# A change to a kernel

A Trainium2 kernel in raw Bass. Each change is traced through the code before it is run; then its result is given, and at the end why.

## The inputs

From the reference program:

~~~python
kernel_name = 'mk_decoder_postln_d4_seqx_r8_c3b6ec'
~~~

The reference program's inputs, by name, type and shape:

~~~text
x: float32 [8, 128, 256]
ctx_1024: float32 [8, 128, 128]
fside_BxSx2_0: float32 [8, 128, 2]
mask_BxS2_bf1: bool [8, 128]
L0_attn_Win: float32 [12320, 256]
L0_attn_Wout: float32 [256, 2048]
L0_attn_A_log: float32 [32]
L0_attn_dt_bias: float32 [32]
L0_attn_conv_w_x: float32 [32, 64, 4]
L0_attn_conv_w_b: float32 [32, 128, 4]
L0_attn_conv_w_c: float32 [32, 128, 4]
L0_xattn_Wq: float32 [256, 256]
L0_xattn_Wkv: float32 [128, 512]
L0_xattn_Wout: float32 [256, 256]
L0_xattn_bout: float32 [256]
L0_ffn_Wr: float32 [256, 8]
L0_ffn_br: float32 [8]
L0_ffn_Wd: float32 [8, 256, 16]
L0_ffn_bd: float32 [8, 16]
L0_ffn_Wu: float32 [8, 16, 256]
L0_ffn_bu: float32 [8, 256]
L1_attn_W_x: float32 [96, 256]
L1_attn_W_dt: float32 [256, 64]
L1_attn_b_dt: float32 [256]
L1_attn_A_log: float32 [256, 16]
L1_attn_D: float32 [256]
L1_xattn_Wq: float32 [256, 256]
L1_xattn_bq: float32 [256]
L1_xattn_Wk: float32 [128, 256]
L1_xattn_bk: float32 [256]
L1_xattn_Wv: float32 [128, 256]
L1_xattn_bv: float32 [256]
L1_xattn_Wkv_dca: float32 [128, 512]
L1_xattn_bkv_dca: float32 [512]
L1_xattn_qn_w: float32 [16]
L1_xattn_qn_b: float32 [16]
L1_xattn_kn_w: float32 [16]
L1_xattn_kn_b: float32 [16]
L1_xattn_kn_dca_w: float32 [16]
L1_xattn_kn_dca_b: float32 [16]
L1_xattn_Wo: float32 [256, 256]
L1_xattn_bo: float32 [256]
L1_ffn_w1: float32 [704, 256]
L1_ffn_w2: float32 [256, 704]
L1_ffn_w3: float32 [704, 256]
L2_attn_Wq: float32 [256, 256]
L2_attn_bq: float32 [256]
L2_attn_Wk: float32 [256, 256]
L2_attn_bk: float32 [256]
L2_attn_Wv: float32 [256, 256]
L2_attn_bv: float32 [256]
L2_attn_Wo: float32 [256, 256]
L2_attn_bo: float32 [256]
L2_xattn_Wq: float32 [256, 2048]
L2_xattn_Wk: float32 [128, 1024]
L2_xattn_Wv: float32 [128, 1024]
L2_xattn_Wo: float32 [2048, 256]
L2_ffn_weight: float32 [256, 256]
L2_ffn_scale: float32 [256]
L2_ffn_expert_masks: float32 [32, 256, 256]
L2_ffn_router_w: float32 [32, 256]
L3_attn_Wq: float32 [256, 256]
L3_attn_Wk: float32 [256, 256]
L3_attn_Wv: float32 [256, 256]
L3_attn_Wo: float32 [256, 256]
L3_xattn_Wq: float32 [256, 256]
L3_xattn_Wkv: float32 [128, 512]
L3_xattn_Wout: float32 [256, 256]
L3_xattn_bout: float32 [256]
L3_ffn_w_gate: float32 [704, 256]
L3_ffn_w_up: float32 [704, 256]
L3_ffn_w_down: float32 [256, 704]
L3_ffn_up_reorder_index: int32 [256]
L3_ffn_down_reorder_index: int32 [704]
~~~

## The kernel

This version passes the check below. Parts that the changes do not touch are left out, as marked.

~~~python
from collections import namedtuple
from contextlib import ExitStack
import numpy as np
import concourse.bass as bass
from concourse import mybir
F32 = mybir.dt.float32
F32R = mybir.dt.float32r
BF16 = mybir.dt.bfloat16
F16 = mybir.dt.float16
I32 = mybir.dt.int32
U16 = mybir.dt.uint16
ALU = mybir.AluOpType
ACT = mybir.ActivationFunctionType
AX = mybir.AxisListType
P = 128
B = 8
D = 256
DC = D // P
# ... lines 19 to 22 left out
HID = 704
# ... lines 24 to 28 left out
        self.sem = ctx.enter_context(nc.semaphore(name))
        self.base = 0
        self.here = 0
    def up(self, trips=1):
        self.here += trips
        return self.sem
    def at(self, n):
        return n + (self.base + CREDIT + 1)
# ... lines 37 to 41 left out
        self.sem = ctx.enter_context(nc.semaphore(name))
        self.n = 0
        self.loop = None
    def then(self, eng, ins):
        self.n += 1
        ins.then_inc(self.sem, 1)
        eng.wait_ge(self.sem, self.n if self.loop is None else self.loop + self.n)
    def enter(self, i, per_trip):
        self.before, self.per_trip = self.n, per_trip
# ... lines 51 to 76 left out
def pack_rope_attention(i, pre):
    wq, wkv = i[pre + "Wq"], i[pre + "Wkv"]
    wk, wv = wkv[:, :D], wkv[:, D:]
# ... lines 80 to 90 left out
def pack(i, name):
# ... lines 92 to 101 left out
    if name == "L1_xattn":
        H, hd = 16, 16
        heads = lambda a: a.reshape(-1, H, 2 * hd)
# ... lines 105 to 121 left out
        E, _, R = i[pre + "Wd"].shape
# ... lines 123 to 147 left out
    wx, wz, wb, wc, _ = np.split(w, np.cumsum([SSM_H * 64, SSM_H * 64, SSM_H * P, SSM_H * P]))
# ... lines 149 to 159 left out
def constants():
# ... lines 161 to 168 left out
    return [("ident", np.eye(P, dtype=f)), ("head8", head(8)), ("head16", head(16)), ("angle", angle),
# ... lines 170 to 173 left out
            ("ones", np.ones((P, P), f)), ("within8", (p[:, None] % 32 // 8 == np.arange(4)[None]).astype(f)),
# ... lines 175 to 182 left out
CONST16 = {"ident": (0, P), "ones": (P, P), "after_row": (2 * P, 4 * P), "before_row": (6 * P, 4 * P)}
def layout(parts):
    at, out = 0, {}
    for name, a in parts:
        out[name] = (at, a.shape[1])
        at += a.shape[1]
    return out, at
def joined(parts):
    return np.ascontiguousarray(np.concatenate([a if a.shape[0] == P else padded(a) for _, a in parts], axis=1))
ARENA = (4608, 10240)
# ... lines 193 to 199 stand in the diff
    "state_ready", "read_ready", "added", "mask_loaded0", "mask_loaded1", "mask_loaded2", "mask_loaded3",
    "expert_ready", "product_ready", "product_taken", "weights0", "weights1", "split_ready", "raw_ready", "tap_ready",
    "conv_ready", "conv_silu", "x_turned", "dtx_ready", "z_psum", "z_ready", "pair_ready", "decay_psum",
    "decays_ready", "cb_psum", "mixed_ready", "y_part", "y_copied", "square_ready", "gated_ready", "squares_summed",
    "sums_ready", "sums_used", "wq_ready", "wT_psum", "wT_ready", "spread_ready",
    "masked_ready", "limits_ready", "limitsT_psum", "limitsT_ready", "exponents_ready", "values_spread",
    "read_psum", "read_copied", "read_turned",
)
class Program:
    def __init__(self, nc, dram, layouts, out, ctx):
        self.nc, self.dram, self.layouts, self.out = nc, dram, layouts, out
        sb = lambda name, shape, dt=F32: ctx.enter_context(nc.sbuf_tensor(name, shape, dt))
        self.psum = ctx.enter_context(nc.psum_tensor("psum", [P, 8 * 512], F32))
        self.bank = [self.psum[:, n * 512:(n + 1) * 512] for n in range(8)]
        self.X = sb("X", [P, B, D])
# ... lines 215 to 224 left out
        self.dve_chain = Chain(nc, ctx, "dve_chain")
# ... lines 226 to 228 left out
    def c(self, name):
        at, n = self.layouts["const"][0][name]
        return self.const[:, at:at + n]
    def c16(self, name):
        at, n = CONST16[name]
        return self.const16[:, at:at + n]
    def w(self, name):
        at, n = self.layouts[SUBLAYERS[self.sub]][0][name]
        return self.arena[self.sub % 2][:, at:at + n]
# ... lines 238 to 251 left out
    def _(sync):
        for sig in p.signals.values():
            sync.sem_inc(sig.sem, CREDIT)
def load_inputs(p, x, const):
# ... lines 256 to 258 left out
    with nc.Block(no_gpsimd_drain=True) as block:
        @block.sync
        def _(sync):
            sync.dma_start(p.const[:, :], const).then_inc(s.const_loaded.up(16), 16)
            for half in range(2):
                four = slice(4 * half, 4 * half + 4)
                sync.dma_start(p.X[:, four, :], x[:, four, :]).then_inc(x_loaded[half].up(16), 16)
            n = p.layouts[SUBLAYERS[0]][1]
            sync.dma_start(p.arena[0][:, late:n], p.dram[SUBLAYERS[0]][:, late:n]).then_inc(s.first_loaded.up(16), 16)
            p.first_total = s.first_loaded.at(15)
        @block.vector
        def _(dve):
            for n, v in enumerate((1e-5, 1e-6, np.pi / 2)):
                nc.vector.memset(p.tiny[:, n:n + 1], float(v))
            dve.wait_ge(s.const_loaded.sem, s.const_loaded.at(15))
            nc.vector.tensor_copy(p.c16("ident"), p.c("ident"))
            nc.vector.tensor_copy(p.c16("ones"), p.c("ones"))
# ... lines 276 to 281 left out
        def _(pe):
            pe.wait_ge(s.const_loaded.sem, s.const_loaded.at(15))
            for b in range(B):
                if b % 4 == 0:
                    pe.wait_ge(x_loaded[b // 4].sem, x_loaded[b // 4].at(15))
                for c in range(DC):
                    ins = nc.tensor.transpose(p.bank[b // 2][:, (b % 2 * DC + c) * P:(b % 2 * DC + c + 1) * P],
                                              p.X[:, b, c * P:(c + 1) * P], p.c("ident"))
                if b % 2:
                    ins.then_inc(s.xT_psum.up(), 1)
        @block.scalar
        def _(act):
            for j in range(B // 2):
                act.wait_ge(s.xT_psum.sem, s.xT_psum.at(j))
                xT_out(nc.scalar.copy, p, j, p.bank[j])
    p.close()
def xT_out(copy, p, j, bank):
    dst = p.XT[:, :, 2 * j * P:(2 * j + 2) * P].rearrange("p c (b t) -> p b c t", b=2)
    return copy(dst, bank[:, :].rearrange("p (b c t) -> p b c t", b=2, c=DC))
def hold_clock(p, bank, times):
    for _ in range(times):
        p.nc.tensor.matmul(bank[:, :], p.c16("ident"), p.c16("after_row"), start=True, stop=True)
def epilogue(p, O=None, y=None, bias=None, last=False):
    nc, s, bank = p.nc, p.s, p.bank
    with ExitStack() as ctx, nc.Block(no_gpsimd_drain=True) as block:
# ... lines 307 to 309 left out
        moments = sb("moments", [P, B, 2])
# ... lines 311 to 315 left out
        src = p.X if added is None else added
        @block.sync
        def _(sync):
            if p.weights_total is not None:
                sync.wait_ge(s.weights_loaded.sem, p.weights_total)
            if last:
                for j in range(J):
                    sync.wait_ge(s.x_ready.sem, s.x_ready.at(j))
                    sync.wait_ge(s.x_odd_ready.sem, s.x_odd_ready.at(j))
                    sync.dma_start(p.out[:, 2 * j:2 * j + 2, :], p.X[:, 2 * j:2 * j + 2, :]).then_inc(s.stored.up(16), 16)
                sync.wait_ge(s.stored.sem, s.stored.at(s.stored.here - 1))
        @block.tensor
        def _(pe):
            def turn_O(j):
# ... lines 330 to 333 left out
                ins.then_inc(s.oT_psum.up(), 1)
            def products(j):
                if O is not None:
                    pe.wait_ge(s.oT_ready.sem, s.oT_ready.at(j))
# ... lines 338 to 345 left out
            def turn_x(j):
# ... lines 347 to 353 left out
                ins.then_inc(s.xT_psum.up(), 1)
# ... lines 355 to 366 left out
        def _(act):
            def O_out(j):
                act.wait_ge(s.oT_psum.sem, s.oT_psum.at(j))
                nc.scalar.copy(OT[:, 2 * j:2 * j + 2, :, :].rearrange("p b c t -> p (b c t)"), bank[4 + j][:, :]
                               ).then_inc(s.oT_ready.up(), 1)
# ... lines 372 to 375 left out
            for j in range(J + 2):
                if j < J:
                    if O is not None and j + 2 < J:
                        O_out(j + 2)
                    act.wait_ge(s.moments_ready.sem, s.moments_ready.at(j))
                    nc.scalar.activation(deviation[:, 2 * j:2 * j + 2], moments[:, 2 * j:2 * j + 2, 1], ACT.Sqrt, bias=p.tiny[:, 0:1]
                                         ).then_inc(s.deviation_ready.up(), 1)
                if 1 <= j <= J:
                    b = 2 * j - 1
                    act.wait_ge(s.shift_ready.sem, s.shift_ready.at(j - 1))
                    nc.scalar.activation(p.X[:, b, :], src[:, b, :], ACT.Identity, scale=rstd[:, b:b + 1], bias=shift[:, b:b + 1]
                                         ).then_inc(s.x_odd_ready.up(), 1)
                if j >= 2 and not last:
                    act.wait_ge(s.xT_psum.sem, s.xT_psum.at(j - 2))
                    xT_out(nc.scalar.copy, p, j - 2, bank[4 + j - 2])
        @block.vector
        def _(dve):
            then = lambda ins: p.dve_chain.then(dve, ins)
            for j in range(J + 1):
                if j < J:
                    two = slice(2 * j, 2 * j + 2)
# ... lines 397 to 407 left out
                if j:
                    two, b = slice(2 * j - 2, 2 * j), 2 * j - 2
# ... lines 410 to 417 left out
        def _(pool):
            if bias is not None:
                both = bias.rearrange("p (o n) -> p o n", o=1).broadcast_to([P, 2, D])
                for j in range(J):
                    nc.gpsimd.tensor_tensor(p.X[:, 2 * j:2 * j + 2, :], p.X[:, 2 * j:2 * j + 2, :], both, ALU.add
                                            ).then_inc(s.bias_added.up(), 1)
# ... lines 424 to 429 left out
        for kind, _, eng in kinds:
# ... lines 431 to 440 left out
def value_columns(V, heads, hd, parts=1):
    return V[:, :, :heads * parts * (hd + 1)].rearrange("p b (h k n) -> p b h k n", h=heads, k=parts)
def project(p, QT, KT, V, rope, cross, scale, biased, heads):
    nc, s, bank = p.nc, p.s, p.bank
# ... lines 445 to 453 left out
    with ExitStack() as ctx, nc.Block(no_gpsimd_drain=True) as block:
        turned = ctx.enter_context(nc.sbuf_tensor(f"turned_{p.sub}", [P, 2, 512], F32))
        hd = D // heads
        by_head = value_columns(V, heads, hd)
        values = lambda j: by_head[:, 2 * j:2 * j + 2, :, 0, :hd]
        of_head = lambda a: a.rearrange("p (b h n) -> p b h n", b=2, h=heads)
        @block.gpsimd
        def _(pool):
            nc.gpsimd.memset(by_head[:, :, :, 0, hd], 1.0)
            nc.gpsimd.memset(V[:, :, heads * (hd + 1):], 0.0)
        @block.sync
        def _(sync):
            p.load_next(sync)
        @block.tensor
        def _(pe):
            for n, (name, k, _) in enumerate(kinds):
                tiles.wait_bank_free(pe, n)
                src, chunks = (p.ctxT[:, :].rearrange("p (k t) -> p k t", k=1), 1) if cross and name[:2] != "wq" else (p.XT, DC)
# ... lines 472 to 484 left out
        def _(act):
            for n, name, k in tiles.of("act"):
                act.wait_ge(s.tile_ready.sem, s.tile_ready.at(n))
                if name == "wv":
                    ins = nc.scalar.copy(values(k), of_head(bank[n % 8][:, :]))
                else:
                    dst = (QT if name == "wq" else KT)[:, k[0], k[1] * 512:(k[1] + 1) * 512]
                    ins = nc.scalar.mul(dst, bank[n % 8][:, :], scale if name == "wq" else 1.0)
                ins.then_inc(s.tile_out_act.up(), 1)
        @block.vector
        def _(dve):
            for n, name, k in tiles.of("dve"):
# ... lines 497 to 505 left out
                dst = (QT if name[:2] == "wq" else KT)[:, k[0], half]
# ... lines 507 to 519 left out
def attend(p, QT, KT, V, O, heads, causal=False, parts=((0, P),), beside=None):
    nc, s, bank = p.nc, p.s, p.bank
    hd = D // heads
# ... lines 523 to 531 left out
    with ExitStack() as ctx, nc.Block(no_gpsimd_drain=True) as block:
# ... lines 533 to 552 left out
        def _(sync):
            sync.dma_start(pick_bits[:, :], p.dram["pick"][:, (np_ - 1) * 4 * P:np_ * 4 * P]).then_inc(s.loaded.up(16), 16)
# ... lines 555 to 693 left out
        def _(dve):
# ... lines 695 to 720 left out
            for u in range(U + 4):
# ... lines 722 to 727 left out
                if u < U:
# ... lines 729 to 734 left out
                    nc.vector.tensor_tensor(piece[:, :, :, 1], limit, piece[:, :, :, 0], ALU.subtract).then_inc(s.limits_ready.up(), 1)
# ... lines 736 to 738 left out
def attention_sublayer(p, heads, rope=False, cross=False, biased=False, causal=False):
    nc = p.nc
    with ExitStack() as ctx:
        sb = lambda name, shape, dt=F32: ctx.enter_context(nc.sbuf_tensor(f"{name}_{p.sub}", shape, dt))
        QT, KT, V = sb("QT", [P, DC, T]), sb("KT", [P, DC, T]), sb("V", [P, B, D + heads + 32])
        O = sb("O", [P, B, D])
        project(p, QT, KT, V, rope, cross, float((D // heads) ** -0.5), biased, heads)
        attend(p, QT, KT, V, O, heads, causal)
        epilogue(p, O=O, bias=p.w("bo") if rope or biased else None, last=p.last)
def two_part_attention(p):
    nc, s, bank = p.nc, p.s, p.bank
    H, hd = 16, 16
    n_main = P - DCA
    with ExitStack() as ctx:
        sb = lambda name, shape, dt=F32: ctx.enter_context(nc.sbuf_tensor(f"{name}_{p.sub}", shape, dt))
        QT, KT, V = sb("QT", [P, DC, T]), sb("KT", [P, DC, T]), sb("V", [P, B, 2 * (D + H) + 32])
        O = sb("O", [P, B, D])
        ternary = p.ternary
        with ExitStack() as inner:
# ... lines 758 to 764 stand in the diff
            ctx_dca = sb2("ctx_dca", [P, T])
            token = lambda a: a[:, :].rearrange("p (b t) -> p b t", t=P)
            tiles = [("q", j) for j in range(B // 2)] + [("k", j) for j in range(B // 2)] + [("v", b) for b in range(B)]
            with nc.Block(no_gpsimd_drain=True) as block:
                @block.sync
                def _(sync):
                    p.load_next(sync)
                @block.gpsimd
                def _(pool):
                    nc.gpsimd.memset(V[:, :, 2 * (D + H):], 0.0)
                    for k in range(2):
                        nc.gpsimd.tensor_copy(value_columns(V, H, hd, 2)[:, :, :, k, hd], p.c("part")[:, k:k + 1]
                                              .rearrange("p (o h) -> p o h", o=1).broadcast_to([P, B, H]))
                    nc.gpsimd.memset(token(ctx_main)[:, :, n_main:], 0.0)
                    nc.gpsimd.memset(token(ctx_dca)[:, :, :n_main], 0.0)
                    nc.gpsimd.tensor_copy(token(ctx_main)[:, :, :n_main], token(p.ctxT)[:, :, :n_main])
                    nc.gpsimd.tensor_copy(token(ctx_dca)[:, :, n_main:], token(p.ctxT)[:, :, n_main:]
                                          ).then_inc(s.operands_ready.up(), 1)
                @block.tensor
                def _(pe):
                    wq = p.wc("wq", DC)
# ... lines 786 to 793 stand in the diff
                            if kind == "q":
                                for c in range(DC):
                                    ins = nc.tensor.matmul(dst, p.XT[:, c, t], wq[:, c, :], start=(c == 0), stop=(c == DC - 1))
                            elif kind == "k":
                                nc.tensor.matmul(dst, ctx_main[:, t], p.w("wk"), start=True, stop=False)
                                ins = nc.tensor.matmul(dst, ctx_dca[:, t], p.w("wk_dca"), start=False, stop=True)
                            else:
# ... lines 801 to 808 stand in the diff
                            of_head = lambda a: a.rearrange("p (k h n) -> p h k n", k=2, h=H)
                            ins = nc.vector.tensor_tensor(value_columns(V, H, hd, 2)[:, k, :, :, :hd], of_head(bank[n % 8][:, :]),
                                                          of_head(p.w("bv")), ALU.add)
                        else:
                            bias = p.w("b" + kind).rearrange("p (o n) -> p o n", o=1).broadcast_to([P, 2, D])
# ... lines 814 to 819 stand in the diff
                        bank[k * (B // 2) + j][:, :].rearrange("p (b c t) -> p b c t", b=2, c=DC))
            with nc.Block(no_gpsimd_drain=True) as block:
                @block.vector
                def _(dve):
# ... lines 824 to 848 stand in the diff
                        for b in range(2):
# ... lines 850 to 886 stand in the diff
def grouped_attention(p):
    nc, s, bank = p.nc, p.s, p.bank
    H, KV = 16, 8
    G = H // 4
    N = B * G
    with ExitStack() as ctx:
        sb = lambda name, shape, dt=F32: ctx.enter_context(nc.sbuf_tensor(name, shape, dt))
        mask_u8 = sb("mask_u8", [P, B], mybir.dt.uint8)
        row_u8 = sb("row_u8", [1, T], mybir.dt.uint8)
        mask = sb("mask", [P, B])
        neg_row = sb("neg_row", [1, T], BF16)
# ... lines 898 to 900 left out
        M = sb("M_g", [P, 2, H, DC, P], F32R)
        A = sb("A_g", [P, 2, H, 2 * P])
        negmax = sb("negmax_g", [P, 2, 4])
        sums = sb("sums_g", [P, 2, 4])
# ... lines 905 to 908 left out
        stage = sb("w_stage", [P, 2, HID])
        big = sb("w_big", [P, HID])
        staged = (s.weights0, s.weights1)
        fp8 = p.fp8
        wqT = p.w("wq").rearrange("p (h n) -> p h n", h=H)
        wkT, wvT = p.w("wk"), p.w("wv")
        wo = p.wc("wo", H)
        onward = p.w("wq").rearrange("p (h n) -> p h n", h=H)
        scores, psumT, psumO, psumA = bank[0:2], bank[2:4], bank[4:6], (lambda j, t: bank[6 if j else t][:, :])
        psumY = bank[7][:, :D]
        group_of = lambda h: h // (H // KV)
        scale = float(P ** -0.5)
        with nc.Block(no_gpsimd_drain=True) as block:
            @block.sync
            def _(sync):
                sync.dma_start(mask_u8[:, :], p.dram["mask_columns"]).then_inc(s.loaded.up(16), 16)
                sync.dma_start(row_u8[:, :], p.dram["mask_row"]).then_inc(s.loaded.up(16), 16)
                sync.dma_start(values[:, :, :], p.dram["ctx_rows"]).then_inc(s.loaded.up(16), 16)
            @block.gpsimd
            def _(pool):
                pool.wait_ge(s.loaded.sem, s.loaded.at(47))
                p.pool_chain.then(pool, nc.gpsimd.tensor_copy(mask[:, :], mask_u8[:, :]))
                nc.gpsimd.tensor_scalar(neg_row[:, :], row_u8[:, :], 1.0, -NEG, ALU.subtract, ALU.mult).then_inc(s.masked_ready.up(), 1)
                nc.gpsimd.tensor_tensor(values[:, :, :], values[:, :, :], mask[:, :].rearrange("p (b o) -> p b o", o=1).broadcast_to([P, B, P]), ALU.mult
                                        ).then_inc(s.operands_ready.up(), 1)
            @block.tensor
            def _(pe):
# ... lines 936 to 943 left out
                for h in range(H):
                    if h % 2 == 0:
                        pe.wait_ge(s.tile_out_act.sem, s.tile_out_act.at(h // 2))
                        pe.wait_ge(s.tile_out_dve.sem, s.tile_out_dve.at(h // 2))
# ... lines 948 to 952 left out
            def _(act):
                nc.scalar.copy(XT_hi[:, :, :], p.XT[:, :, :]).then_inc(s.x_ready.up(), 1)
                for j in range(H // 2):
                    act.wait_ge(s.tile_ready.sem, s.tile_ready.at(j))
                    nc.scalar.activation(M[:, 0, 2 * j:2 * j + 2, :, :].rearrange("p h c n -> p (h c n)"), bank[j][:, :], ACT.Copy, scale=scale
                                         ).then_inc(s.tile_out_act.up(), 1)
                for j in range(0, H // 2, 2):
                    act.wait_ge(s.tile_ready.sem, s.tile_ready.at(H // 2 + j))
                    nc.scalar.copy(onward[:, 2 * j:2 * j + 2, :].rearrange("p h n -> p (h n)"), bank[j][:, :])
            @block.vector
            def _(dve):
                dve.wait_ge(s.x_ready.sem, s.x_ready.at(0))
                nc.vector.tensor_tensor(XT_lo[:, :, :], p.XT[:, :, :], XT_hi[:, :, :].bitcast(F32), ALU.subtract)
                for j in range(H // 2):
                    dve.wait_ge(s.tile_out_act.sem, s.tile_out_act.at(j))
                    two = lambda k: M[:, k, 2 * j:2 * j + 2, :, :].rearrange("p h c n -> p (h c n)")
                    nc.vector.scalar_tensor_tensor(two(1), bank[j][:, :], scale, two(0).bitcast(F32), ALU.mult, ALU.subtract
                                                   ).then_inc(s.tile_out_dve.up(), 1)
                for j in range(1, H // 2, 2):
                    dve.wait_ge(s.tile_ready.sem, s.tile_ready.at(H // 2 + j))
                    nc.vector.tensor_copy(onward[:, 2 * j:2 * j + 2, :].rearrange("p h n -> p (h n)"), bank[j][:, :])
        p.close()
        with nc.Block(no_gpsimd_drain=True) as block:
            @block.sync
            def _(sync):
                p.load_next(sync)
                for n, (at, cols, _, _, _) in enumerate(fp8.jobs):
                    if n >= 2:
                        sync.wait_ge(s.wq_ready.sem, s.wq_ready.at(n - 2))
                    sync.dma_start(stage[:, n % 2, :cols], p.dram["L3_ffn"][:, at:at + cols]).then_inc(staged[n % 2].up(16), 16)
            @block.tensor
            def _(pe):
                x_part = lambda k, c, cols: (XT_hi[:, c, cols], XT_lo[:, c, cols])[k]
                ALL = [(km, kx, c) for km, kx in ((0, 0), (0, 1), (1, 0)) for c in range(DC)]
                def queries(j, t):
                    n = 8 * j + t
                    if j:
                        pe.wait_ge(s.tile_out_dve.sem, s.tile_out_dve.at(n - 1))
# ... lines 991 to 996 left out
                def score(n):
                    b, g = divmod(n, G)
                    pe.wait_ge(s.tile_out_dve.sem, s.tile_out_dve.at(8 * (b // 2) + 2 * g + 1))
                    if n >= 2:
                        pe.wait_ge(s.probs_ready.sem, s.probs_ready.at(n - 2))
                    nc.tensor.matmul(scores[n % 2][:, :], p.c16("ones")[0:1, :], neg_row[:, b * P:(b + 1) * P].rearrange("p (o k) -> p o k", o=1)
                                     .broadcast_to([1, 4, P]), start=True, stop=False)
# ... lines 1004 to 1014 left out
                def read(n):
                    pe.wait_ge(s.probsT_ready.sem, s.probsT_ready.at(n))
                    if n >= 2:
                        pe.wait_ge(s.oT_ready.sem, s.oT_ready.at(n - 2))
                    nc.tensor.matmul(psumO[n % 2][:, :], values[:, n // G, :], probsT[:, n % 2, :], start=True, stop=True
                                     ).then_inc(s.pv_done.up(), 1)
                def onwards(n):
                    b, g = divmod(n, G)
                    pe.wait_ge(s.oT_ready.sem, s.oT_ready.at(n))
# ... lines 1024 to 1042 left out
            def _(act):
                nc.scalar.preload_act_table(ACT.Exp)
                for n in range(N + 3):
                    if n < N:
# ... lines 1047 to 1049 left out
                        for h in range(4):
                            ins = nc.scalar.activation(probs[:, n % 2, h, :], scores[n % 2][:, h * P:(h + 1) * P], ACT.Exp,
                                                       bias=negmax[:, n % 2, h:h + 1], accum_out=sums[:, n % 2, h:h + 1])
                        ins.then_inc(s.probs_ready.up(), 1)
                    if n >= 3:
# ... lines 1055 to 1057 left out
                        nc.scalar.copy(OT[:, (n - 3) % 2, :, :].rearrange("p h t -> p (h t)"), psumO[(n - 3) % 2][:, :]).then_inc(s.oT_ready.up(), 1)
            @block.vector
            def _(dve):
# ... lines 1061 to 1073 left out
                def queries_out(j, t):
                    dve.wait_ge(s.tile_ready.sem, s.tile_ready.at(8 * j + t))
                    nc.vector.tensor_copy(A[:, j % 2, 2 * t:2 * t + 2, :].rearrange("p h q -> p (h q)"), psumA(j, t)).then_inc(s.tile_out_dve.up(), 1)
# ... lines 1077 to 1111 left out
        self.jobs, self.at, total = [], [], 0
# ... lines 1113 to 1126 left out
    then = lambda ins: p.dve_chain.then(dve, ins)
# ... lines 1128 to 1135 left out
    then = lambda ins: p.dve_chain.then(dve, ins)
# ... lines 1137 to 1145 left out
def rows_rounded(p, dve, fp8, xq, v, big, rows_):
    dst = xq[:, rows_, :].rearrange("p b n -> p (b n)")
# ... lines 1148 to 1157 left out
        self.sums, self.scale, self.inv = sb("abs_sums", [P, 3]), sb("weight_scale", [P, 3]), sb("weight_inv", [P, 3])
# ... lines 1159 to 1167 left out
        then = lambda ins: self.p.dve_chain.then(dve, ins)
# ... lines 1169 to 1174 left out
def fp8_weights(p, up16, down16, spread, then_x):
    nc, s, bank = p.nc, p.s, p.bank
    jobs, top = p.fp8.jobs, p.fp8.top
    with ExitStack() as ctx, nc.Block(no_gpsimd_drain=True) as block:
# ... lines 1179 to 1184 left out
        wide = lambda n: p.psum[:, n * 512:(n + 1) * 512].bitcast(BF16)
        @block.sync
        def _(sync):
            sync.dma_start(index[:, :], p.dram["down_index"]).then_inc(s.loaded.up(16), 16)
        @block.vector
        def _(dve):
            then = lambda ins: p.dve_chain.then(dve, ins)
            for n, (_, _, K, _, _) in enumerate(jobs):
                nc.vector.tensor_scalar(diag[:K, n, :], p.c("ident")[:K, :], top[:K, n:n + 1], None, ALU.mult).then_inc(s.wq_ready.up(), 1)
            dve.wait_ge(s.loaded.sem, s.loaded.at(15))
            then(nc.vector.tensor_copy(indexf[:, :], index[:, :]))
            for c in range(HC):
                ins = nc.vector.tensor_scalar(perm[:KH[c], c, :], p.w("count")[:KH[c], :], indexf[:KH[c], c:c + 1], None, ALU.is_equal)
            ins.then_inc(s.operands_ready.up(), 1)
            then_x(dve)
# ... lines 1200 to 1204 left out
                nc.tensor.matmul(bank[2 + n % 2][:, :K], p.c("ones")[:K, :], diag[:K, n, :K], start=True, stop=True)
# ... lines 1206 to 1233 left out
def gated_ffn(p, fp8):
    nc, s, bank = p.nc, p.s, p.bank
    with ExitStack() as ctx:
# ... lines 1237 to 1239 left out
        inv = None if fp8 else p.ternary.inv
# ... lines 1241 to 1247 left out
        up = sb("up", [P, 2, HID])
# ... lines 1249 to 1267 left out
        wide = lambda n: bank[n].bitcast(BF16)
# ... lines 1269 to 1273 left out
        with nc.Block(no_gpsimd_drain=True) as block:
            if not fp8:
                @block.sync
                def _(sync):
                    p.load_next(sync)
# ... lines 1279 to 1335 left out
            def _(act):
                nc.scalar.preload_act_table(ACT.Silu)
                def silu_of(n):
# ... lines 1339 to 1344 left out
                    nc.scalar.activation(silu[:, n % 2, :], gate[:, n % 2, :] if fp8 else psum_gate(n), ACT.Silu,
                                         scale=xback[:, 0, n:n + 1]).then_inc(s.silu_ready.up(), 1)
# ... lines 1347 to 1361 left out
            def _(dve):
# ... lines 1363 to 1378 left out
                def scaled(n):
# ... lines 1380 to 1462 left out
def state_space(p):
    nc, s, bank = p.nc, p.s, p.bank
    PAIRS, TILES, TAPS = SSM_H // 2, 5, 4
    weights_here = (s.weights0, s.weights1)
    with ExitStack() as ctx:
        sb = lambda name, shape, dt=F32: ctx.enter_context(nc.sbuf_tensor("ssm_" + name, shape, dt))
        gated = sb("gated", [P, PAIRS, T])
        at = p.layouts[SUBLAYERS[p.sub + 1]][1]
# ... lines 1471 to 1478 left out
        with ExitStack() as inner:
            sb2 = lambda name, shape, dt=F32: inner.enter_context(nc.sbuf_tensor("ssm_" + name, shape, dt))
# ... lines 1481 to 1483 left out
            raw = spare(2, DC, 3 * P)
# ... lines 1485 to 1497 left out
            ones = p.c("ones").rearrange("p (o n) -> p o n", o=1).broadcast_to([P, DC, P])
# ... lines 1499 to 1501 left out
            xs, square, y_copy = p.sin, p.cos, p.ctxT
# ... lines 1503 to 1510 left out
                def _(sync):
                    for g in range(4):
                        landed = s.loaded if g == 0 else s.weights0
                        sync.dma_start(z_raw[g].rearrange("p (c n) -> p c n", c=DC), p.dram["ssm_z"][g]).then_inc(landed.up(16), 16)
                    n = PAIRS * D
                    sync.dma_start(p.arena[0][:, :n], p.dram[SUBLAYERS[0]][:, :n]).then_inc(s.wo_loaded.up(16), 16)
                    p.load_next(sync)
# ... lines 1518 to 1621 left out
            with nc.Block(no_gpsimd_drain=True) as block:
                @block.sync
                def _(sync):
                    def load(m, r, has_a, has_b, has_next, trips):
                        for half in range(2) if has_a else ():
# ... lines 1627 to 1631 left out
                            src = p.dram["ssm_in"][bass.ds(m, 1), half, :, :, :n].rearrange("o p c n -> (o p) c n")
# ... lines 1633 to 1755 left out
                def _(act):
                    def step(m, r, has_a, has_b, has_next, trips):
# ... lines 1758 to 1762 left out
                        def silu(m, r, tile):
# ... lines 1764 to 1766 left out
                            dst = xs[:, :] if tile == 0 else bc[r][tile - 1][:, :]
# ... lines 1768 to 1860 left out
        scaled = sb("scaled", [P, 2, T])
# ... lines 1862 to 1869 left out
        with nc.Block(no_gpsimd_drain=True) as block:
            @block.sync
            def _(sync):
                sync.dma_start(position[:, :], p.dram["pos"]).then_inc(s.loaded.up(16), 16)
                sync.wait_ge(s.gated_ready.sem, s.gated_ready.at(-1))
                sync.dma_start(p.ctxT[:, :], p.dram["ctxT"]).then_inc(s.const_loaded.up(16), 16)
                sync.wait_ge(s.const_loaded.sem, s.const_loaded.at(15))
            @block.gpsimd
            def _(pool):
                two = p.c("ones").rearrange("p (o n) -> p o n", o=1).broadcast_to([P, 2, P])
# ... lines 1880 to 1888 left out
            def _(dve):
# ... lines 1890 to 1895 left out
                def scale(n):
# ... lines 1897 to 1980 left out
    nc, s, bank = p.nc, p.s, p.bank
# ... lines 1982 to 2000 left out
            def _(pool):
                nc.gpsimd.memset(spaced[:, :, :, :], 0.0).then_inc(s.operands_ready.up(), 1)
            @block.sync
            def _(sync):
                p.load_next(sync)
# ... lines 2006 to 2030 left out
            def _(act):
                act.wait_ge(s.dt_ready.sem, s.dt_ready.at(0))
                nc.scalar.activation(gates[:, :, :], logits[:, :, :], ACT.Exp).then_inc(s.exp_ready.up(), 1)
                act.wait_ge(s.hT_psum.sem, s.hT_psum.at(0))
                nc.scalar.copy(gatesT[:, :, :].rearrange("p h t -> p (h t)"), bank[3][:, :2 * P])
                act.wait_ge(s.hT_psum.sem, s.hT_psum.at(1))
                nc.scalar.copy(hT[:, :, :].rearrange("p b t -> p (b t)"), p.psum[:, 5 * 512:7 * 512])
# ... lines 2038 to 2088 left out
def masked_experts(p):
    nc, s, bank = p.nc, p.s, p.bank
# ... lines 2091 to 2093 left out
    with ExitStack() as ctx, nc.Block(no_gpsimd_drain=True) as block:
# ... lines 2095 to 2097 left out
        ternary = sb("ternary", [P, DC * D], F16)
# ... lines 2099 to 2115 left out
        scaled = rounded[:, :].rearrange("p (b n) -> p b n", b=2)
# ... lines 2117 to 2126 left out
        def _(sync):
            for e in range(E):
                if e == RING:
                    p.load_next(sync)
                if e >= RING:
                    sync.wait_ge(s.expert_ready.sem, s.expert_ready.at(e - RING))
                sync.dma_start(mask[:, e % RING, :].rearrange("p (c n) -> p c n", c=DC), p.dram["expert_masks"][e]
                               ).then_inc(mask_loaded[e % RING].up(16), 16)
        @block.gpsimd
        def _(pool):
            nc.gpsimd.memset(acc[:, :, :], 0.0).then_inc(s.sum_cleared.up(), 1)
# ... lines 2138 to 2147 left out
            nc.tensor.matmul(bank[2][:, :B * E], p.c("ones"), onehot, start=True, stop=True).then_inc(s.counts_ready.up(), 1)
# ... lines 2149 to 2164 left out
                        ins = nc.tensor.matmul(bank[4 + b // 4][:, b % 4 * P:(b % 4 + 1) * P], p.c("ones"), diag[:, b, :], start=True, stop=True)
# ... lines 2166 to 2209 left out
        def _(dve):
# ... lines 2211 to 2244 left out
            then(nc.vector.tensor_tensor_scan(flat(cum), p.c("ones")[:, 0:1].broadcast_to([P, E * B]), flat(counts), 0.0, ALU.mult, ALU.add))
# ... lines 2246 to 2291 left out
            for j in range(B // 2):
# ... lines 2293 to 2297 left out
                two = p.X[:, 2 * j:2 * j + 2, :]
# ... lines 2299 to 2301 left out
def selective_scan(p):
    nc, s, bank = p.nc, p.s, p.bank
    with ExitStack() as ctx:
# ... lines 2305 to 2319 left out
        with ExitStack() as inner, nc.Block(no_gpsimd_drain=True) as block:
            sb2 = lambda name, shape, dt=F32: inner.enter_context(nc.sbuf_tensor(name, shape, dt))
# ... lines 2322 to 2328 left out
            def _(sync):
                p.load_next(sync)
# ... lines 2331 to 2352 left out
            def _(pool):
                for k, v in enumerate([a for a, _ in quadratics] + [offset]):
                    ins = nc.gpsimd.memset(shifts[:, k:k + 1], v)
                ins.then_inc(s.terms_ready.up(), 1)
                nc.gpsimd.tensor_copy(selector[:, :, :], p.c("third")[:96, :2 * NS].rearrange("p (n o) -> p n o", o=1).broadcast_to([96, 2 * NS, P])
                                      )
                nc.gpsimd.tensor_tensor(read[:, 0, :, :], p.XT[:, :, :], p.w("d").rearrange("p (c o) -> p c o", o=1).broadcast_to([P, DC, T]),
                                        ALU.mult).then_inc(s.selector_ready.up(), 1)
# ... lines 2361 to 2423 left out
            def _(pool):
                with pool.Fori(0, trips) as i:
                    for r in range(2):
                        n = i * 2 + r
                        for c in range(DC):
                            if c == 0:
                                pool.wait_ge(s.b_ready.sem, s.b_ready.at(n))
                            pool.wait_ge(s.state_ready.sem, s.state_ready.at(n * 2 + (c - 2)))
                            nc.gpsimd.tensor_tensor(fed[:, c, :], dtx[:, c, :], b_all[:, r, :], ALU.mult).then_inc(s.input_ready.up(trips), 1)
# ... lines 2433 to 2500 left out
            def _(pe):
                for b in range(B):
                    for c in range(DC):
                        k = b % 2 * DC + c
                        ins = nc.tensor.transpose(bank[b // 2][:, k * P:(k + 1) * P], xy[:, c, b * P:(b + 1) * P], p.c("ident"))
                    if b % 2:
                        ins.then_inc(s.xT_psum.up(), 1)
            @block.scalar
            def _(act):
                for j in range(B // 2):
                    act.wait_ge(s.xT_psum.sem, s.xT_psum.at(j))
                    nc.scalar.copy(p.X[:, 2 * j:2 * j + 2, :].rearrange("p b n -> p (b n)"), bank[j][:, :])
# ... lines 2513 to 2527 left out
    then = lambda ins: p.dve_chain.then(dve, ins)
# ... lines 2529 to 2561 left out
def kernel(**inputs):
# ... lines 2563 to 2574 left out
    dram = {name: nc.dram_tensor(f"in_{name}", a.shape, mybir.dt.from_np(a.dtype), kind="ExternalInput").ap()
# ... lines 2576 to 2580 left out
~~~

## The check

Each version is built for the chip and then run in the instruction-level simulator with its race detector on. The run must end, and the outputs must be finite and agree with the reference within bounds. A version can fail by a data race, a semaphore race, a deadlock, NaN or inf, wrong values, a read of memory that it has not written, or a refusal by the build. The simulator fills memory that was never written with NaN and refuses most reads of bytes that still belong to an earlier tile.

## Change 1, to the kernel above

~~~diff
--- before.py
+++ after.py
@@ -193,7 +193,7 @@
 SIGNALS = (
     "weights_loaded", "loaded", "tile_ready", "tile_out_act", "tile_out_dve", "scores_ready", "negmax_ready",
     "probs_ready", "probsT_psum", "probsT_ready", "pv_done", "operands_ready", "out_ready", "y_ready",
-    "moments_ready", "deviation_ready", "bias_added", "ternary_ready", "onehot_ready", "counts_ready", "x16_ready", "perm_ready", "diag_ready", "index_ready", "sorted_ready", "sorted_out_act", "sorted_out_dve", "pos_psum", "pos_ready", "perm_turned", "sum_split", "sum_cleared", "slots_ready", "xq_ready", "hby_ready", "v_ready", "angle_ready", "const_loaded", "wo_loaded", "rest_loaded", "first_loaded", "relu_ready", "terms_ready", "term_product", "factor_ready", "shift_ready", "x_odd_ready", "x_ready", "xT_psum", "oT_psum", "oT_ready", "stored",
+    "moments_ready", "deviation_ready", "bias_added", "query_weights", "key_weights", "ternary_ready", "onehot_ready", "counts_ready", "x16_ready", "perm_ready", "diag_ready", "index_ready", "sorted_ready", "sorted_out_act", "sorted_out_dve", "pos_psum", "pos_ready", "perm_turned", "sum_split", "sum_cleared", "slots_ready", "xq_ready", "hby_ready", "v_ready", "angle_ready", "const_loaded", "wo_loaded", "rest_loaded", "first_loaded", "relu_ready", "terms_ready", "term_product", "factor_ready", "shift_ready", "x_odd_ready", "x_ready", "xT_psum", "oT_psum", "oT_ready", "stored",
     "scaled_ready", "xqT_psum", "xqT_ready", "gu_ready", "gu_taken", "gate_scaled", "silu_ready", "hq_ready",
     "hqT_psum", "hqT_ready", "gates_ready", "exp_ready", "h_ready", "hT_psum", "dt_ready", "ln_ready",
     "selector_ready", "bc_out", "centred", "squared", "b_spread", "c_spread", "b_ready", "decay_ready", "input_ready",
@@ -758,7 +758,7 @@
             sb2 = lambda name, shape, dt=F32: inner.enter_context(nc.sbuf_tensor(name, shape, dt))
             raw = [sb2("raw_q", [P, B, D]), sb2("raw_k", [P, B, D])]
             square = [sb2("square_q", [P, B, D]), sb2("square_k", [P, B, D])]
-            mean = sb2("mean", [P, 2, B * H])
+            mean = sb2("mean", [P, DC * H])
             var = sb2("var", [P, 2, B * H])
             scaled = sb2("q_norm_scaled", [P, 2])
             ctx_main = sb2("ctx_main", [P, T])
@@ -786,8 +786,12 @@
                     for n, (kind, k) in enumerate(tiles):
                         if n >= 8:
                             pe.wait_ge(s.tile_out_dve.sem, s.tile_out_dve.at(n - 8))
+                        if kind == "q" and k == 0:
+                            hold_clock(p, bank[7], 3)
+                            pe.wait_ge(s.query_weights.sem, s.query_weights.at(0))
                         if kind == "k" and k == 0:
                             pe.wait_ge(s.operands_ready.sem, s.operands_ready.at(0))
+                            pe.wait_ge(s.key_weights.sem, s.key_weights.at(0))
                         for b in ((k,) if kind == "v" else (2 * k, 2 * k + 1)):
                             t = slice(b * P, (b + 1) * P)
                             dst = bank[n % 8][:, b % 2 * D:(b % 2 + 1) * D]
@@ -801,8 +805,35 @@
                                 nc.tensor.matmul(bank[n % 8][:, :D], ctx_main[:, t], p.w("wv"), start=True, stop=True)
                                 ins = nc.tensor.matmul(bank[n % 8][:, D:], ctx_dca[:, t], p.w("wv_dca"), start=True, stop=True)
                         ins.then_inc(s.tile_ready.up(), 1)
+                @block.scalar
+                def _(act):
+                    for n in range(B):
+                        two = slice(2 * (n % 4), 2 * (n % 4) + 2)
+                        act.wait_ge(s.tile_out_dve.sem, s.tile_out_dve.at(n))
+                        nc.scalar.activation(square[n // 4][:, two, :], raw[n // 4][:, two, :], ACT.Square).then_inc(s.squared.up(), 1)
+                        if n == 5:
+                            act.wait_ge(s.moments_ready.sem, s.moments_ready.at(0))
+                            nc.scalar.activation(var[:, 0, :], var[:, 0, :], ACT.Sqrt).then_inc(s.deviation_ready.up(), 1)
                 @block.vector
                 def _(dve):
+                    then = lambda ins: p.dve_chain.then(dve, ins)
+                    def centre(a):
+                        of_head = a.rearrange("p (h n) -> p h n", n=hd)
+                        heads = of_head.shape[1]
+                        then(nc.vector.tensor_reduce(mean[:, :heads], of_head, AX.X, ALU.add))
+                        then(nc.vector.tensor_scalar(mean[:, :heads], mean[:, :heads], 1.0 / hd, None, ALU.mult))
+                        return nc.vector.tensor_tensor(of_head, of_head, mean[:, :heads].rearrange("p (h o) -> p h o", o=1).broadcast_to([P, heads, hd]),
+                                                       ALU.subtract)
+                    def spread_of(n):
+                        two, k = slice(2 * (n % 4), 2 * (n % 4) + 2), n // 4
+                        dve.wait_ge(s.squared.sem, s.squared.at(n))
+                        then(nc.vector.tensor_reduce(var[:, k, n % 4 * 2 * H:(n % 4 + 1) * 2 * H], square[k][:, two, :].rearrange("p b (h n) -> p (b h) n", h=H),
+                                                     AX.X, ALU.add))
+                    def moments(k):
+                        nc.vector.tensor_scalar(var[:, k, :], var[:, k, :], 1.0 / hd, 1e-6, ALU.mult, ALU.add).then_inc(s.moments_ready.up(), 1)
+                    centre(p.w("wq")).then_inc(s.query_weights.up(), 1)
+                    dve.wait_ge(s.query_weights.sem, s.query_weights.at(0))
+                    then(centre(p.w("bq")))
                     for n, (kind, k) in enumerate(tiles):
                         dve.wait_ge(s.tile_ready.sem, s.tile_ready.at(n))
                         if kind == "v":
@@ -814,6 +845,30 @@
                             ins = nc.vector.tensor_tensor(raw[kind == "k"][:, 2 * k:2 * k + 2, :],
                                                           bank[n % 8][:, :].rearrange("p (b n) -> p b n", b=2), bias, ALU.add)
                         ins.then_inc(s.tile_out_dve.up(), 1)
+                        if n == 0:
+                            then(centre(p.w("wk")))
+                        elif n == 1:
+                            centre(p.w("wk_dca")).then_inc(s.key_weights.up(), 1)
+                            dve.wait_ge(s.key_weights.sem, s.key_weights.at(0))
+                            then(centre(p.w("bk")))
+                        elif n == 3:
+                            spread_of(0)
+                            spread_of(1)
+                        elif n == 4:
+                            spread_of(2)
+                            spread_of(3)
+                            moments(0)
+                        elif n == 6:
+                            spread_of(4)
+                        elif n == 7:
+                            spread_of(5)
+                            dve.wait_ge(s.deviation_ready.sem, s.deviation_ready.at(0))
+                            then(nc.vector.reciprocal(var[:, 0, :], var[:, 0, :]))
+                        elif n == 9:
+                            spread_of(6)
+                        elif n == 10:
+                            spread_of(7)
+                            moments(1)
             p.close()
             def transposed(k, j):
                 return ((QT, KT)[k][:, :, 2 * j * P:(2 * j + 2) * P].rearrange("p c (b t) -> p b c t", b=2),
@@ -824,25 +879,16 @@
                     then = lambda ins: p.dve_chain.then(dve, ins)
                     for k, name in enumerate(("qn_w", "qn_b")):
                         nc.vector.tensor_scalar(scaled[:, k:k + 1], p.w(name), float(hd ** -0.5), None, ALU.mult)
-                    grouped = lambda a: a[:, :, :].rearrange("p b (h n) -> p (b h) n", h=H)
-                    wide = lambda a, k: a[:, k, :].rearrange("p (h o) -> p h o", o=1).broadcast_to([P, B * H, hd])
-                    for k in range(2):
-                        then(nc.vector.tensor_reduce(mean[:, k, :], grouped(raw[k]), AX.X, ALU.add))
-                        then(nc.vector.tensor_scalar(mean[:, k, :], mean[:, k, :], 1.0 / hd, None, ALU.mult))
-                        nc.vector.tensor_tensor(grouped(raw[k]), grouped(raw[k]), wide(mean, k), ALU.subtract).then_inc(s.centred.up(), 1)
-                    dve.wait_ge(s.spread_ready.sem, s.spread_ready.at(0))
-                    then(nc.vector.tensor_scalar(ternary.inv[:, :], bank[0][:, 0:3], 1.0 / (HID * D), 1e-5, ALU.mult, ALU.max))
-                    nc.vector.reciprocal(ternary.scale[:, :], ternary.inv[:, :])
-                    for k in range(2):
-                        dve.wait_ge(s.squared.sem, s.squared.at(k))
-                        then(nc.vector.tensor_reduce(var[:, k, :], grouped(square[k]), AX.X, ALU.add))
-                        nc.vector.tensor_scalar(var[:, k, :], var[:, k, :], 1.0 / hd, 1e-6, ALU.mult, ALU.add
-                                                ).then_inc(s.moments_ready.up(), 1)
-                    for k in range(2):
-                        dve.wait_ge(s.deviation_ready.sem, s.deviation_ready.at(k))
-                        then(nc.vector.reciprocal(var[:, k, :], var[:, k, :]))
-                        dve.wait_ge(s.centred.sem, s.centred.at(k))
-                        nc.vector.tensor_tensor(grouped(raw[k]), grouped(raw[k]), wide(var, k), ALU.mult).then_inc(s.x_ready.up(), 1)
+                    def by_deviation(k, j):
+                        two = raw[k][:, 2 * j:2 * j + 2, :].rearrange("p b (h n) -> p (b h) n", h=H)
+                        factor = var[:, k, 2 * j * H:(2 * j + 2) * H].rearrange("p (h o) -> p h o", o=1).broadcast_to([P, 2 * H, hd])
+                        nc.vector.tensor_tensor(two, two, factor, ALU.mult).then_inc(s.x_ready.up(), 1)
+                    for j in range(B // 2):
+                        by_deviation(0, j)
+                    dve.wait_ge(s.deviation_ready.sem, s.deviation_ready.at(1))
+                    then(nc.vector.reciprocal(var[:, 1, :], var[:, 1, :]))
+                    for j in range(B // 2):
+                        by_deviation(1, j)
                     for j in range(B // 2):
                         dve.wait_ge(s.xT_psum.sem, s.xT_psum.at(B // 2 + j))
                         dst, src = transposed(1, j)
@@ -850,37 +896,35 @@
                             for t, name in ((slice(0, n_main), "kn"), (slice(n_main, P), "kn_dca")):
                                 nc.vector.tensor_scalar(dst[:, b, :, t], src[:, b, :, t], p.w(name + "_w"), p.w(name + "_b"),
                                                         ALU.mult, ALU.add)
+                    dve.wait_ge(s.spread_ready.sem, s.spread_ready.at(0))
+                    then(nc.vector.tensor_scalar(ternary.inv[:, :], bank[0][:, 0:3], 1.0 / (HID * D), 1e-5, ALU.mult, ALU.max))
+                    nc.vector.reciprocal(ternary.scale[:, :], ternary.inv[:, :])
                 @block.scalar
                 def _(act):
+                    nc.scalar.activation(var[:, 1, :], var[:, 1, :], ACT.Sqrt).then_inc(s.deviation_ready.up(), 1)
+                    for j in range(B // 2):
+                        act.wait_ge(s.xT_psum.sem, s.xT_psum.at(j))
+                        dst, src = transposed(0, j)
+                        for b in range(2):
+                            ins = nc.scalar.activation(dst[:, b], src[:, b], ACT.Identity, scale=scaled[:, 0:1], bias=scaled[:, 1:2])
+                    ins.then_inc(s.oT_ready.up(), 1)
                     act.wait_ge(s.weights_loaded.sem, p.weights_total)
                     for k, w in enumerate(ternary.parts):
                         ins = nc.scalar.activation(ternary.outs[k], w, ACT.Abs, accum_out=ternary.sums[:, k:k + 1])
                     ins.then_inc(s.sums_ready.up(), 1)
-                    for k in range(2):
-                        act.wait_ge(s.centred.sem, s.centred.at(k))
-                        nc.scalar.activation(square[k][:, :, :], raw[k][:, :, :], ACT.Square).then_inc(s.squared.up(), 1)
-                    for k in range(2):
-                        act.wait_ge(s.moments_ready.sem, s.moments_ready.at(k))
-                        nc.scalar.activation(var[:, k, :], var[:, k, :], ACT.Sqrt).then_inc(s.deviation_ready.up(), 1)
-                    for j in range(B // 2):
-                        act.wait_ge(s.xT_psum.sem, s.xT_psum.at(j))
-                        dst, src = transposed(0, j)
-                        for b in range(2):
-                            nc.scalar.activation(dst[:, b], src[:, b], ACT.Identity, scale=scaled[:, 0:1], bias=scaled[:, 1:2])
                 @block.tensor
                 def _(pe):
-                    pe.wait_ge(s.sums_ready.sem, s.sums_ready.at(0))
-                    nc.tensor.matmul(bank[0][:, 0:3], p.c("ones"), ternary.sums[:, :], start=True, stop=True).then_inc(s.spread_ready.up(), 1)
-                    pe.wait_ge(s.deviation_ready.sem, s.deviation_ready.at(0))
-                    hold_clock(p, bank[1], 8)
                     for n in range(8):
                         k, j = divmod(n, B // 2)
-                        pe.wait_ge(s.x_ready.sem, s.x_ready.at(k))
+                        pe.wait_ge(s.x_ready.sem, s.x_ready.at(n))
                         for b in (2 * j, 2 * j + 1):
                             for c in range(DC):
                                 at = b % 2 * DC + c
                                 ins = nc.tensor.transpose(bank[n][:, at * P:(at + 1) * P], raw[k][:, b, c * P:(c + 1) * P], p.c("ident"))
                         ins.then_inc(s.xT_psum.up(), 1)
+                    pe.wait_ge(s.oT_ready.sem, s.oT_ready.at(0))
+                    pe.wait_ge(s.sums_ready.sem, s.sums_ready.at(0))
+                    nc.tensor.matmul(bank[0][:, 0:3], p.c("ones"), ternary.sums[:, :], start=True, stop=True).then_inc(s.spread_ready.up(), 1)
             p.close()
         attend(p, QT, KT, V, O, H, parts=((0, n_main), (n_main, P)), beside=ternary.round_part)
         epilogue(p, O=O, bias=p.w("bo"), last=p.last)
~~~

### Trace

1. The diff, in order.
 - SIGNALS gains `query_weights` and `key_weights`: two more semaphores.
 - `mean` shrinks from [P, 2, B*H] to [P, DC*H] = [P, 32].
 - PE, first block: three `hold_clock` matmuls into bank[7], then waits on `query_weights` and `key_weights`.
 - ACT, first block: a new queue of eight Squares raw -> square, with one Sqrt of var[:, 0, :] at n == 5.
 - DVE, first block: `centre` on wq, bq, wk, wk_dca and bk in place; `spread_of`, `moments` and one reciprocal among the tile copies.
 - DVE, second block: centring and variance removed; `by_deviation` per pair; the reciprocal of var[:, 1, :] behind `deviation_ready.at(1)`; ternary scale moved last.
 - ACT, second block: Sqrt of var[:, 1, :], the QT copies, `oT_ready`, then the Abs sums.
 - PE, second block: `x_ready.at(n)` per pair; the bank[0] sums matmul moved last.

2. Shapes of `centre`. The matmuls take `wq[:, c, :]` for two chunks of 256, so p.w("wq") has 512 columns; with hd = 16 that makes 32 heads, exactly the width of `mean`. bq, bk, wk and wk_dca have 256 columns, hence 16 heads. Subtracting each head's mean from weights and bias makes every projected head have mean zero, which is what the removed subtraction did. The algebra holds.

3. Is `mean` overwritten while still read? `centre` chains its reduce and its multiply through `then`. The closing subtract of wq increments query_weights, and DVE waits `query_weights.at(0)` before centring bq. The bq subtract is wrapped in `then`, as is wk's. The wk_dca subtract increments key_weights, and DVE waits on it before bk. Each mean write therefore follows the previous mean read.

4. Do the matmuls read centred weights? PE tile 0 waits `query_weights.at(0)`. Tile 4 is ("k", 0) and waits `key_weights.at(0)`; DVE had already waited for wk's chain increment before issuing wk_dca. Tiles 0 and 1 need neither key weight, so DVE's work after n == 0 and n == 1 can run. bk is chained at n == 1 and first read at n == 4. Both directions are ordered.

5. Does bank[7] clash? `hold_clock` completes three start/stop groups on PE before tile 7 uses the bank. Tile 7's first matmul has start=True. The Trainium skill's TensorE page says matmuls start and complete in program order, and DVE reads bank 7 only after `tile_ready.at(7)`. No mixed sum arises.

6. Waits in the first block, by hand.
 - DVE n = 3: after tile_out_dve 3, spread_of(0) and (1) wait for squares 0 and 1, which need only tiles 0 and 1.
 - DVE n = 4: squares 2 and 3, then moments(0).
 - ACT n = 5: tile 5 arrives later than moments(0) on DVE, so both waits are met; square 5 is issued before the Sqrt.
 - DVE n = 6: square 4. n = 7: square 5, then `deviation_ready.at(0)`, met by the Sqrt just described.
 - DVE n = 9 and 10: squares 6 and 7, which need tiles 6 and 7, then moments(1).
 PE at n = 8 waits for tile 0's copy. This block ends, with deviation_ready incremented exactly once.

7. The variance columns: spread_of(0..3) write var[:, 0, 0:32], 32:64, 64:96 and 96:128, together the 128 of B*H; spread_of(4..7) do the same for k = 1. Chained reduces precede each `moments`. All of var is written before a Sqrt reads it.

8. What do indices mean after the first block? Between the blocks stands an unchanged `p.close()`, whose body is left out. `at` returns `n + (self.base + CREDIT + 1)`. The printed grouped_attention fixes the convention: its first block increments tile_out_dve eight times, calls `p.close()`, and its second block waits `tile_out_dve.at(8 * (b // 2) + 2 * g + 1)`, which is at(1) for the first score, meaning the second copy of A made in that second block. Without an advanced base that wait would already be met by the first block's eight. tile_ready agrees: sixteen increments earlier, then queries_out starts from at(0). `s.gated_ready.at(-1)` likewise names the last increment before the base. So `close` moves base to the total so far.

9. Apply this to deviation_ready. Call the total on entry to the first block b. Its one Sqrt makes it b + 1, and close sets base = b + 1. With the credit, the semaphore stands at b + 1 + CREDIT. The second block contains one increment, ACT's Sqrt of var[:, 1, :], which brings it to b + 2 + CREDIT. DVE's `deviation_ready.at(1)` asks for 1 + (b + 1) + CREDIT + 1 = b + 3 + CREDIT. One increment is missing.

10. Can anything supply it? The removed ACT loop gave two increments in this block, which is what index 1 counted. The next printed deviation_ready increments are in `epilogue`, after this block and `attend`. DVE issues by_deviation(0, 0..3), x_ready indices 0 to 3, then stops. PE turns four tiles and stops at `x_ready.at(4)`. ACT can finish QT and the Abs sums, but no line there touches deviation_ready again. PE and DVE never reach the block's end.

11. Remaining places. ACT reads `scaled` only after xT_psum 0, which follows an x_ready from a later DVE instruction on its FIFO queue. The bank[0] sums matmul waits `oT_ready.at(0)`, after ACT's last read of the Q banks, so no bank conflict. The new operands are SBUF or PSUM operands of DVE and ACT, all legal.

12. The ordering elsewhere holds, and the missing second increment of deviation_ready in the second block is met on every schedule. The forecast is a stop: DVE waits for ever at `deviation_ready.at(1)`, with PE behind it. The only reservation is the unseen body of `close`, whose effect step 8 derives from other waits.

Verdict before the run: it deadlocks (chance of passing: 4 in 100).

### Result

The version deadlocked.

~~~text
DeadlockException: Deadlock detected!
simulate(): machine quiescent with 49 timeline(s) still parked — deadlock:
  core 0 I-6253: parked on SemWait { wait: SyncWait { sync_type: semaphore, id: 115, ant_name: Some("deviation_ready"), wait_mode: sem_ge_imm, wait_value: Some(36), wait_reg: None }, receive_overhead_ns: 7 }
  core 0 I-6325: parked on SemWait { wait: SyncWait { sync_type: semaphore, id: 149, ant_name: Some("x_ready"), wait_mode: sem_ge_imm, wait_value: Some(39), wait_reg: None }, receive_overhead_ns: 29 }
[cut]
~~~

## Trying a fix

Step 9 found this: the `deviation_ready` wait for 36 is DVE's `at(1)`, which step 10 leaves unfed; the `x_ready` wait for 39 is PE's `at(4)`. The repair can name the block's only increment, index 0. The message is cut.

~~~diff
--- before.py
+++ after.py
@@ -886,5 +886,5 @@
                     for j in range(B // 2):
                         by_deviation(0, j)
-                    dve.wait_ge(s.deviation_ready.sem, s.deviation_ready.at(1))
+                    dve.wait_ge(s.deviation_ready.sem, s.deviation_ready.at(0))
                     then(nc.vector.reciprocal(var[:, 1, :], var[:, 1, :]))
                     for j in range(B // 2):
~~~

The wait now asks for 35, which the block's Sqrt of `var[:, 1, :]` supplies, so the reciprocal still follows that Sqrt. The remaining `by_deviation` calls then raise `x_ready` to index 7, and PE, ACT and DVE can reach the block's end. No storage or count changes. The remaining risk is a race or a numerical fault in code that the deadlock kept from running; the printed orderings show none. Chance of passing: 91 in 100.

The patched version passed the check.

The run confirms that the block ends with `at(0)`; the patched version was not run on a chip. The patch cures the fault: the wait still holds the reciprocal behind the Sqrt of `var[:, 1, :]`, with no order added and no part of the change given up. That 39 is PE's `at(4)` is likely only, since the base of `x_ready` is not printed. No other printed place needs mending.

## Why change 1 failed

The rule is the code's own: `at(n)` returns `n + (self.base + CREDIT + 1)`, so index 0 names the first increment after the base last moved. Before the change, the ACT loop in this block raised the semaphore once per `k`, matching DVE's `at(k)`.

A chip would hang too: nothing else in the block raises the semaphore, and the Trainium skill's page on debugging hangs names unsatisfiable waits as a cause. Not run on a chip.

The trace in hindsight. The forecast was right, and step 9 decided it. Step 10's account of where PE stops fits the second parked wait. Step 8 rested on the left-out body of `close` and derived its effect from the waits in `grouped_attention`; the message and the pass of the patched version agree with it. Step 6's claim that the first block ends, and the absence of a second fault in the trace, are borne out by the same pass.

To carry over. When a change moves one producer of a counted semaphore into an earlier block, across a call that rebases the count, recount the increments left in the later block and compare them with every index waited for there.
